# A change to a kernel

A Trainium2 kernel in Tile. Each change is traced through the code before it is run; then its result is given, and at the end why.

## The reference

~~~python
import numpy as np
import jax
import jax.numpy as jnp
def _softmax(x, axis=-1):
    return jax.nn.softmax(x, axis=axis)
def _gelu(x):
    return jax.nn.gelu(x, approximate=True)
def _silu(x):
    return jax.nn.silu(x)
def _sigmoid(x):
    return jax.nn.sigmoid(x)
def _layernorm(x, axis=-1, eps=1e-5):
    m = jnp.mean(x, axis=axis, keepdims=True)
    v = jnp.var(x, axis=axis, keepdims=True)
    return (x - m) / jnp.sqrt(v + eps)
def _scatter_add(tgt, idx, src, axis=0):
    return tgt.at[idx].add(src)
def _segment_sum(src, seg, n):
    return jax.ops.segment_sum(src, seg, n)
kernel_name = 'mk_adj_preln_d2_adj_256_2c36fb'
def setup_inputs(seed: int = 0):
    np.random.seed(seed)
    _w = jnp.asarray
    def _rec_inputs():
        import jax
        import jax.numpy as jnp
        _gk = jax.random.key(seed)
        x = -0.0005207 + 1.001 * jax.random.normal(jax.random.fold_in(_gk, 1), (16, 1024, 256), jnp.float32)
        _a = jax.random.bernoulli(jax.random.fold_in(_gk, 2), 0.015625, (16, 1024, 1024))
        _a = jnp.logical_or(_a, jnp.swapaxes(_a, -1, -2))
        _a = jnp.logical_or(_a, jnp.eye(1024, dtype=bool))
        adj = _a.astype(jnp.int32)
        return x, adj
    x, adj = _rec_inputs()
    def _L0_gnn_setup():
        import jax, jax.numpy as jnp
        import numpy as np
        B, N, D, H = (4, 2048, 256, 8)
        HD = D // H
        DFF = 4 * D
        EPS = 1e-05
        def layer_norm(x, gamma, beta):
            mu = jnp.mean(x, axis=-1, keepdims=True)
            var = jnp.mean(jnp.square(x - mu), axis=-1, keepdims=True)
            return (x - mu) * jax.lax.rsqrt(var + EPS) * gamma + beta
        key = jax.random.key(seed)
        ks = jax.random.split(key, 10)
        x = jax.random.normal(ks[0], (B, N, D), dtype=jnp.float32)
        adj = jax.random.randint(ks[1], (B, N, N), 0, 2).astype(jnp.int32)
        idx = jnp.arange(N)
        adj = adj.at[:, idx, idx].set(1)
        gamma1 = 1.0 + 0.02 * jax.random.normal(ks[2], (D,), dtype=jnp.float32)
        beta1 = 0.02 * jax.random.normal(ks[3], (D,), dtype=jnp.float32)
        gamma2 = 1.0 + 0.02 * jax.random.normal(ks[4], (D,), dtype=jnp.float32)
        beta2 = 0.02 * jax.random.normal(ks[5], (D,), dtype=jnp.float32)
        W1 = 0.02 * jax.random.normal(ks[6], (D, DFF), dtype=jnp.float32)
        b1 = 0.01 * jax.random.normal(ks[7], (DFF,), dtype=jnp.float32)
        W2 = 0.02 * jax.random.normal(ks[8], (DFF, D), dtype=jnp.float32)
        b2 = 0.01 * jax.random.normal(ks[9], (D,), dtype=jnp.float32)
        return {'x': x, 'adj_matrix': adj, 'gamma1': gamma1, 'beta1': beta1, 'gamma2': gamma2, 'beta2': beta2, 'W1': W1, 'b1': b1, 'W2': W2, 'b2': b2}
    _L0_gnn_all = _L0_gnn_setup()
    _L0_gnn_in = {k: v for k, v in _L0_gnn_all.items() if k in ('gamma1', 'beta1', 'gamma2', 'beta2', 'W1', 'b1', 'W2', 'b2', )}
    del _L0_gnn_all
    def _L1_gnn_setup():
        import jax, jax.numpy as jnp
        import numpy as np
        B, N, F_IN, F_OUT = (1, 8192, 256, 256)
        ALPHA = 0.2
        NEG_INF = -9000000000000000.0
        key = jax.random.key(seed)
        ks = jax.random.split(key, 8)
        feat = jax.random.normal(ks[0], (B, N, F_IN), dtype=jnp.float32)
        adj = jax.random.randint(ks[1], (B, N, N), 0, 2, dtype=jnp.int32)
        s = 1.414 * (6.0 / (F_IN + F_OUT)) ** 0.5
        W = jax.random.uniform(ks[2], (F_IN, F_OUT), minval=-s, maxval=s, dtype=jnp.float32)
        a_1 = jax.random.normal(ks[3], (F_OUT, 1), dtype=jnp.float32) * 0.1
        a_2 = jax.random.normal(ks[4], (F_OUT, 1), dtype=jnp.float32) * 0.1
        a_12 = jax.random.normal(ks[5], (F_OUT, F_OUT), dtype=jnp.float32) * (1.0 / F_OUT ** 0.5)
        W_1 = jax.random.uniform(ks[6], (F_IN, F_OUT), minval=-s, maxval=s, dtype=jnp.float32)
        W_2 = jax.random.uniform(ks[7], (F_IN, F_OUT), minval=-s, maxval=s, dtype=jnp.float32)
        return {'feat': feat, 'adj': adj, 'W': W, 'a_1': a_1, 'a_2': a_2, 'a_12': a_12, 'W_1': W_1, 'W_2': W_2}
    _L1_gnn_all = _L1_gnn_setup()
    _L1_gnn_in = {k: v for k, v in _L1_gnn_all.items() if k in ('W', 'a_1', 'a_2', 'a_12', 'W_1', 'W_2', )}
    del _L1_gnn_all
    return {
        "x": x,
        "adj": adj,
        "L0_gnn_gamma1": _L0_gnn_in["gamma1"],
        "L0_gnn_beta1": _L0_gnn_in["beta1"],
        "L0_gnn_gamma2": _L0_gnn_in["gamma2"],
        "L0_gnn_beta2": _L0_gnn_in["beta2"],
        "L0_gnn_W1": _L0_gnn_in["W1"],
        "L0_gnn_b1": _L0_gnn_in["b1"],
        "L0_gnn_W2": _L0_gnn_in["W2"],
        "L0_gnn_b2": _L0_gnn_in["b2"],
        "L1_gnn_W": _L1_gnn_in["W"],
        "L1_gnn_a_1": _L1_gnn_in["a_1"],
        "L1_gnn_a_2": _L1_gnn_in["a_2"],
        "L1_gnn_a_12": _L1_gnn_in["a_12"],
        "L1_gnn_W_1": _L1_gnn_in["W_1"],
        "L1_gnn_W_2": _L1_gnn_in["W_2"],
    }
def reference(x, adj, L0_gnn_gamma1, L0_gnn_beta1, L0_gnn_gamma2, L0_gnn_beta2, L0_gnn_W1, L0_gnn_b1, L0_gnn_W2, L0_gnn_b2, L1_gnn_W, L1_gnn_a_1, L1_gnn_a_2, L1_gnn_a_12, L1_gnn_W_1, L1_gnn_W_2):
    import jax
    import jax.numpy as jnp
    def _L0_gnn_ref(x, adj_matrix, gamma1, beta1, gamma2, beta2, W1, b1, W2, b2):
        import jax, jax.numpy as jnp
        import numpy as np
        B, N, D, H = (4, 2048, 256, 8)
        HD = D // H
        DFF = 4 * D
        EPS = 1e-05
        def layer_norm(x, gamma, beta):
            mu = jnp.mean(x, axis=-1, keepdims=True)
            var = jnp.mean(jnp.square(x - mu), axis=-1, keepdims=True)
            return (x - mu) * jax.lax.rsqrt(var + EPS) * gamma + beta
        b_, n_, d_ = x.shape
        normed = layer_norm(x, gamma1, beta1)
        qkv = normed.reshape(b_, n_, H, HD).transpose(0, 2, 1, 3)
        scale = 1.0 / jnp.sqrt(jnp.asarray(HD, dtype=x.dtype))
        scores = jnp.einsum('bhqd,bhkd->bhqk', qkv, qkv) * scale
        mask = adj_matrix[:, None, :, :] > 0
        masked = jnp.where(mask, scores, -jnp.inf)
        attn = jax.nn.softmax(masked, axis=-1)
        out = jnp.einsum('bhqk,bhkd->bhqd', attn, qkv)
        out = out.transpose(0, 2, 1, 3).reshape(b_, n_, d_)
        x = x + out
        y = layer_norm(x, gamma2, beta2)
        mlp = jax.nn.gelu(y @ W1 + b1, approximate=False) @ W2 + b2
        return x + mlp
    def _L1_gnn_ref(feat, adj, W, a_1, a_2, a_12, W_1, W_2):
        import jax, jax.numpy as jnp
        import numpy as np
        B, N, F_IN, F_OUT = (1, 8192, 256, 256)
        ALPHA = 0.2
        NEG_INF = -9000000000000000.0
        h = jnp.matmul(feat, W)
        Ax = jnp.matmul(h, a_1)
        Ay = jnp.matmul(h, a_2)
        A_xy = jnp.matmul(jnp.matmul(h, a_12), jnp.swapaxes(h, 1, 2))
        logits = jnp.swapaxes(Ax, 1, 2) + Ay + A_xy
        e = jax.nn.leaky_relu(logits, negative_slope=ALPHA)
        e = jnp.where(adj > 0, e, NEG_INF)
        attention = jax.nn.softmax(e, axis=-1)
        h_prime = jnp.matmul(attention, feat)
        h_out = jnp.matmul(feat, W_1) + jnp.matmul(h_prime, W_2)
        return jax.nn.elu(h_out)
    h = jnp.maximum(_layernorm(x, axis=-1), 0.0)
    x = x + _L0_gnn_ref(h, adj, L0_gnn_gamma1, L0_gnn_beta1, L0_gnn_gamma2, L0_gnn_beta2, L0_gnn_W1, L0_gnn_b1, L0_gnn_W2, L0_gnn_b2)
    h = jnp.maximum(_layernorm(x, axis=-1), 0.0)
    x = x + _L1_gnn_ref(h, adj, L1_gnn_W, L1_gnn_a_1, L1_gnn_a_2, L1_gnn_a_12, L1_gnn_W_1, L1_gnn_W_2)
    return x
~~~

## The kernel

This version passes the check below. Parts that the changes do not touch are left out, as marked.

~~~python
import math
from contextlib import ExitStack
import concourse.bass as bass
import concourse.tile as tile
from concourse import mybir
from concourse.masks import make_identity
from concourse._compat import with_exitstack
F32 = mybir.dt.float32
BF16 = mybir.dt.bfloat16
I32 = mybir.dt.int32
AF = mybir.ActivationFunctionType
ALU = mybir.AluOpType
P = 128
EPS = 1e-5
NEG = -(2.0**53)
ALPHA = 0.2
@with_exitstack
def general_path(
    ctx: ExitStack,
    tc: tile.TileContext,
    x: bass.AP,
    adj: bass.AP,
# ... lines 23 to 37 left out
):
    nc = tc.nc
    B, N, D = x.shape
    DFF = W1.shape[1]
    H, HD = 8, D // 8
    SLOT = 64
    NT = N // P
    NPAIR = H // 2
    DC = D // P
    FC = DFF // P
    QW = 512
    NQH = N // QW
    TPH = QW // P
    SCALE = 1.0 / math.sqrt(HD)
    const = ctx.enter_context(tc.tile_pool(name="const", bufs=1))
    xp = ctx.enter_context(tc.tile_pool(name="xp", bufs=2))
    adjp = ctx.enter_context(tc.tile_pool(name="adjp", bufs=2))
    mqp = ctx.enter_context(tc.tile_pool(name="mqp", bufs=NT + 2))
    mkp = ctx.enter_context(tc.tile_pool(name="mkp", bufs=NT))
    bigp = ctx.enter_context(tc.tile_pool(name="bigp", bufs=3))
    midp = ctx.enter_context(tc.tile_pool(name="midp", bufs=5))
    rowp = ctx.enter_context(tc.tile_pool(name="rowp", bufs=5))
    tmpp = ctx.enter_context(tc.tile_pool(name="tmpp", bufs=2))
    smallp = ctx.enter_context(tc.tile_pool(name="smallp", bufs=3))
    psc = ctx.enter_context(tc.tile_pool(name="psc", bufs=3, space=bass.MemoryType.PSUM))
    psm = ctx.enter_context(tc.tile_pool(name="psm", bufs=2, space=bass.MemoryType.PSUM))
    def sc_tile(name):
        return psc.tile([P, 2, QW], F32, tag="sc", name=name)
    def ps_tile(shape, name, dtype=F32):
        return psm.tile(shape, dtype, tag="ps", name=name)
    def load_x():
        xt = xp.tile([P, NT, D], F32, tag="x", name=f"x_{b}")
        nc.sync.dma_start(xt, x[bass.ds(bi, 1)].rearrange("o (t p) d -> p (o t) d", p=P))
        return xt
    def load_mask(t):
        a = adjp.tile([P, N], I32, tag="adj", name=f"adj_{b}_{t}")
        nc.sync.dma_start(a, adj[bass.ds(bi, 1), t * P : (t + 1) * P, :].rearrange("o p k -> p (o k)"))
        m = mqp.tile([P, N], BF16, tag="mq", name=f"mq_{b}_{t}")
        nc.vector.tensor_scalar(m, a, 0.0, NEG, op0=ALU.is_le, op1=ALU.mult)
        return m
    ident = const.tile([P, P], F32, name="ident")
    make_identity(nc, ident)
    identb = const.tile([P, P], BF16, name="identb")
    nc.vector.tensor_copy(identb, ident)
    mhalf = const.tile([P, NT], F32, name="mhalf")
    nc.gpsimd.memset(mhalf, -0.5)
    def broadcast_row(src, name):
        t = const.tile([P, D], F32, name=name)
        nc.scalar.dma_start(t, bass.AP(tensor=src.tensor, offset=src.offset, ap=[[0, P], [1, D]]))
        return t
    def columns(src, n, name):
        t = const.tile([P, n], F32, name=name)
        nc.scalar.dma_start(t, bass.AP(tensor=src.tensor, offset=src.offset, ap=[[1, P], [P, n]]))
        return t
    def weight(src, name):
        k, n = src.shape
        t = const.tile([P, k // P, n], F32, name=name)
        nc.scalar.dma_start(t, src.rearrange("(c p) n -> p c n", p=P))
        return t
# ... lines 97 to 105 left out
    w2 = weight(W2, "w2")
# ... lines 107 to 110 left out
    def norm_stats(src, nt, name):
        st = smallp.tile([P, nt, nc.vector.BN_STATS_DIM], F32, tag="st", name=f"st_{name}")
        mv = smallp.tile([P, nt, nc.vector.BN_AGGR_DIM], F32, tag="mv", name=f"mv_{name}")
        for t in range(nt):
            nc.vector.bn_stats(st[:, t, :], src[:, t, :])
            nc.vector.bn_aggr(mv[:, t, :], st[:, t, :])
        ve = smallp.tile([P, nt], F32, tag="ve", name=f"ve_{name}")
        nc.vector.tensor_scalar_add(ve, mv[:, :, 1], EPS)
        rs = smallp.tile([P, nt], F32, tag="rs", name=f"rs_{name}")
        nc.gpsimd.tensor_tensor(rs, ve, mhalf[:, :nt], op=ALU.pow)
        return mv, rs
    def normalize(dst, src, mv, rs, t):
        nc.vector.tensor_scalar(
            dst, src, mv[:, t, 0:1], rs[:, t : t + 1], op0=ALU.subtract, op1=ALU.mult
        )
    b = 0
    with tc.For_i(0, B, 1) as bi:
# ... lines 128 to 130 left out
        h = midp.tile([P, NT, D], F32, tag="mid", name=f"h_{b}")
# ... lines 132 to 134 left out
        va = bigp.tile([P, NT, H, SLOT], F32, tag="big", name=f"va_{b}")
# ... lines 136 to 138 left out
        kT = bigp.tile([P, NPAIR, N], F32, tag="big", name=f"kT_{b}")
        for t in range(NT):
            nrm = tmpp.tile([P, D], F32, tag="w1", bufs=4, name=f"nrm_{b}_{t}")
# ... lines 142 to 154 left out
        qT = bigp.tile([P, NPAIR, N], F32, tag="big", name=f"qT_{b}")
        for t in range(NT):
            mx = smallp.tile([P, H], F32, tag="mx", name=f"mx_{b}_{t}")
# ... lines 158 to 181 left out
            bad = smallp.tile([P, H], F32, tag="bad", name=f"bad_{b}_{t}")
            nc.vector.tensor_scalar(bad, mx, 1.0e23, 0.0, op0=ALU.mult, op1=ALU.mult)
            qa = tmpp.tile([P, H, SLOT], F32, tag="w2", name=f"qa_{b}_{t}")
# ... lines 185 to 193 left out
        for kt in range(NT):
# ... lines 195 to 197 left out
            m = mkp.tile([P, N], BF16, tag="mk", name=f"mk_{b}_{kt}")
            nc.scalar.copy(m, pt.rearrange("p t q -> p (t q)"))
            mk.append(m)
        def scores(pr, qh, kt):
            sc = sc_tile(f"s2_{b}_{pr}_{qh}_{kt}")
            qs = slice(qh * QW, (qh + 1) * QW)
            for j in range(2):
                nc.tensor.matmul(sc[:, j, :], identb, mk[kt][:, qs], start=True, stop=False)
            for j in range(2):
                r = j * SLOT
                nc.tensor.matmul(
                    sc[:, j, :],
                    kT[r : r + HD + 1, pr, kt * P : (kt + 1) * P],
                    qT[r : r + HD + 1, pr, qs],
                    start=False,
                    stop=True,
                )
            e = rowp.tile([P, 2, QW], F32, tag="row", name=f"e_{b}_{pr}_{qh}_{kt}")
            nc.scalar.activation(e, sc, AF.Exp, scale=SCALE)
            return e
        o_ps = {}
        def weigh(pr, qh, kt, e):
            if kt == 0:
                o_ps[pr, qh] = ps_tile([P, QW], f"o_{b}_{pr}_{qh}")
            o = o_ps[pr, qh]
            for j in range(2):
                nc.tensor.matmul(
                    o[j * SLOT : (j + 1) * SLOT, :],
                    va[:, kt, 2 * pr + j, :],
                    e[:, j, :],
                    start=(kt == 0),
                    stop=(kt == NT - 1),
                )
            if kt < NT - 1:
                return
            os = tmpp.tile([P, QW], F32, tag="w2", name=f"os_{b}_{pr}_{qh}")
            nc.vector.tensor_copy(os, o)
            pt = ps_tile([P, TPH, 2, SLOT], f"pto_{b}_{pr}_{qh}")
            for t in range(TPH):
                nc.tensor.transpose(
                    pt[:, t].rearrange("p j s -> p (j s)"), os[:, t * P : (t + 1) * P], ident
                )
            rl = smallp.tile([P, TPH, 2], F32, tag="rl", name=f"rl_{b}_{pr}_{qh}")
            nc.vector.reciprocal(rl, pt[:, :, :, HD])
            ot = tmpp.tile([P, TPH, 2, HD], F32, tag="w1", bufs=4, name=f"ot_{b}_{pr}_{qh}")
            nc.vector.tensor_mul(
                ot, pt[:, :, :, :HD], rl.unsqueeze(3).to_broadcast([P, TPH, 2, HD])
            )
            hs = h[:, qh * TPH : (qh + 1) * TPH, pr * 2 * HD : (pr + 1) * 2 * HD]
            nc.gpsimd.tensor_add(hs, hs, ot.rearrange("p t j d -> p t (j d)"))
        units = [(pr, qh, kt) for pr in range(NPAIR) for qh in range(NQH) for kt in range(NT)]
        before = None
# ... lines 250 to 256 left out
        for qh in range(NQH):
            y = rowp.tile([P, TPH, D], F32, tag="row", name=f"y_{b}_{qh}")
            yT = midp.tile([P, DC, QW], F32, tag="mid", name=f"yT_{b}_{qh}")
# ... lines 260 to 276 left out
            hid = bigp.tile([P, FC, QW], F32, tag="big", name=f"hid_{b}_{qh}")
# ... lines 278 to 291 left out
            for t in range(TPH):
                po = ps_tile([P, D], f"po_{b}_{qh}_{t}")
                for f in range(FC):
                    nc.tensor.matmul(
                        po,
                        hid[:, f, t * P : (t + 1) * P],
                        w2[:, f, :],
                        start=(f == 0),
                        stop=(f == FC - 1),
# ... lines 301 to 304 left out
        fT = midp.tile([P, DC, N], F32, tag="mid", name=f"fT_{b}")
        for qh in range(NQH):
            ft = rowp.tile([P, TPH, D], F32, tag="row", name=f"ft_{b}_{qh}")
            for t in range(TPH):
                normalize(ft[:, t, :], xt[:, qh * TPH + t, :], mv, rs, qh * TPH + t)
            for dc in range(DC):
                pt = ps_tile([P, TPH, P], f"ptf_{b}_{qh}_{dc}")
                for t in range(TPH):
                    nc.tensor.transpose(pt[:, t, :], ft[:, t, dc * P : (dc + 1) * P], ident)
# ... lines 314 to 316 left out
        hT = midp.tile([P, DC, N], F32, tag="mid", name=f"hT_{b}")
        tT = midp.tile([P, DC, N], F32, tag="mid", name=f"tT_{b}")
        def project(dst, wt, src, name, bias=None):
            for oc in range(DC):
                pp = sc_tile(f"{name}_{b}_{oc}")
                for dc in range(DC):
                    for qh in range(NQH):
                        nc.tensor.matmul(
                            pp[:, qh, :],
                            wt[:, dc, oc * P : (oc + 1) * P],
                            src[:, dc, qh * QW : (qh + 1) * QW],
                            start=(dc == 0),
                            stop=(dc == DC - 1),
                        )
                pf = pp.rearrange("p c q -> p (c q)")
                if bias is None:
                    nc.scalar.copy(dst[:, oc, :], pf)
                else:
                    nc.vector.tensor_scalar_add(dst[:, oc, :], pf, bias[:, oc : oc + 1])
        project(hT, wl, fT, "phT")
        project(tT, wa, hT, "ptT", a1c)
        pay = ps_tile([P, NT], f"pay_{b}")
        for t in range(NT):
            for dc in range(DC):
# ... lines 341 to 347 left out
        ay = smallp.tile([P, NT], F32, tag="ay", name=f"ay_{b}")
        nc.vector.tensor_copy(ay, pay)
        gw = midp.tile([P, NT, D], F32, tag="mid", name=f"gw_{b}")
        for t0 in range(0, NT, 2):
            pg = ps_tile([P, 2, D], f"pg_{b}_{t0}")
            for t in range(t0, t0 + 2):
                for dc in range(DC):
# ... lines 355 to 362 left out
        def logits(t):
# ... lines 364 to 373 left out
            e = rowp.tile([P, N], F32, tag="row", name=f"e1_{b}_{t}")
# ... lines 375 to 377 left out
            m1 = smallp.tile([P, 3], F32, tag="m1", name=f"m1_{b}_{t}")
            nc.vector.tensor_tensor_reduce(
                e, e, mq[t], 1.0, -3.0e38, op0=ALU.add, op1=ALU.max, accum_out=m1[:, 0:1]
            )
            nc.vector.scalar_tensor_tensor(e, e, ALPHA, e, op0=ALU.mult, op1=ALU.max)
# ... lines 383 to 386 left out
            l1 = smallp.tile([P, 2], F32, tag="l1", name=f"l1_{b}_{t}")
            nc.scalar.activation(e, e, AF.Exp, bias=m1[:, 2:3], accum_out=l1[:, 0:1])
            nc.vector.reciprocal(l1[:, 1:2], l1[:, 0:1])
            return e, l1
        def attend(t, e, l1):
            pt = sc_tile(f"ptp_{b}_{t}").rearrange("p c (k q) -> p (c k) q", q=P)
            for kt in range(NT):
                nc.tensor.transpose(pt[:, kt, :], e[:, kt * P : (kt + 1) * P], ident)
            pT = rowp.tile([P, NT, P], F32, tag="row", name=f"pT_{b}_{t}")
            nc.scalar.copy(pT[:, : NT // 2], pt[:, : NT // 2])
            nc.vector.tensor_copy(pT[:, NT // 2 :], pt[:, NT // 2 :])
            pf = ps_tile([P, D], f"pf_{b}_{t}")
            for dc in range(DC):
                nc.tensor.matmul(
# ... lines 401 to 406 left out
            z = tmpp.tile([P, D], F32, tag="w1", bufs=4, name=f"z_{b}_{t}")
            nc.scalar.copy(z, pf)
            pa = ps_tile([P, D], f"pa_{b}_{t}")
            for kt in range(NT):
                nc.tensor.matmul(
                    pa, pT[:, kt, :], gw[:, kt, :], start=(kt == 0), stop=(kt == NT - 1)
                )
            nc.vector.scalar_tensor_tensor(z, pa, l1[:, 1:2], z, op0=ALU.mult, op1=ALU.add)
            en = tmpp.tile([P, D], F32, tag="w1", bufs=4, name=f"en_{b}_{t}")
            nc.vector.tensor_scalar_min(en, z, 0.0)
            nc.scalar.activation(en, en, AF.Exp)
            nc.vector.tensor_scalar_add(en, en, -1.0)
            nc.vector.scalar_tensor_tensor(z, z, 0.0, en, op0=ALU.max, op1=ALU.add)
            nc.gpsimd.tensor_add(z, z, xt[:, t, :])
            nc.sync.dma_start(out[bass.ds(bi, 1), t * P : (t + 1) * P, :].rearrange("o p d -> p (o d)"), z)
        before = None
        for t in range(NT):
# ... lines 424 to 449 left out
):
    nc = tc.nc
    B, N, D = x.shape
    DFF = W1.shape[1]
    H, HD = 8, D // 8
    GH = 4
    NG = H // GH
    NT = N // P
    DC = D // P
    FC = DFF // P
    QW = 512
    NQH = N // QW
    TPH = QW // P
    CW = 256
    NCH = N // CW
    TPC = CW // P
    SCALE = 1.0 / math.sqrt(HD)
    pool = lambda name, bufs, **kw: ctx.enter_context(tc.tile_pool(name=name, bufs=bufs, **kw))
    const = pool("const", 1)
    xap = pool("xap", 2)
    xbp = pool("xbp", NT + 2)
    adjp = pool("adjp", 2)
    mqp = pool("mqp", 2)
    mkp = pool("mkp", 2)
    hp = pool("hp", 2)
    vp = pool("vp", 2)
    midp = pool("midp", 3)
    ep = pool("ep", 4)
    lp1 = pool("lp1", 2)
    tmpp = pool("tmpp", 2)
    smallp = pool("smallp", 3)
    psc = pool("psc", 1, space=bass.MemoryType.PSUM)
    pso = pool("pso", 1, space=bass.MemoryType.PSUM)
    psm = pool("psm", 2, space=bass.MemoryType.PSUM)
    def ps_tile(shape, name, dtype=F32):
        return psm.tile(shape, dtype, tag="ps", name=name)
    def load_mask(b, t, tag, bufs):
        m = mqp.tile([P, N], BF16, tag=tag, bufs=bufs, name=f"{tag}_{b}_{t}")
        for c in range(0, N, QW):
            a = adjp.tile([P, QW], I32, tag="adj", name=f"adj_{tag}_{b}_{t}_{c}")
            nc.sync.dma_start(a, adj[b, t * P : (t + 1) * P, c : c + QW])
            nc.vector.tensor_scalar(m[:, c : c + QW], a, 0.0, NEG, op0=ALU.is_le, op1=ALU.mult)
        return m
    ident = const.tile([P, P], F32, name="ident")
    make_identity(nc, ident)
    identb = const.tile([P, P], BF16, name="identb")
    nc.vector.tensor_copy(identb, ident)
    ones = const.tile([P, HD], F32, name="ones")
    nc.gpsimd.memset(ones, 1.0)
    mhalf = const.tile([P, NT], F32, name="mhalf")
    nc.gpsimd.memset(mhalf, -0.5)
    def broadcast_row(src, name):
        t = const.tile([P, D], F32, name=name)
        nc.scalar.dma_start(t, bass.AP(tensor=src.tensor, offset=src.offset, ap=[[0, P], [1, D]]))
        return t
    def columns(src, n, name):
        t = const.tile([P, n], F32, name=name)
        nc.scalar.dma_start(t, bass.AP(tensor=src.tensor, offset=src.offset, ap=[[1, P], [P, n]]))
        return t
    def weight(src, name, pad=0):
        k, n = src.shape
        t = const.tile([P, k // P, n + pad], F32, name=name)
        nc.scalar.dma_start(t[:, :, :n], src.rearrange("(c p) n -> p c n", p=P))
        return t
    g1 = broadcast_row(gamma1, "g1")
    be1 = broadcast_row(beta1, "be1")
# ... lines 516 to 521 left out
    w1 = weight(W1, "w1")
    w2 = weight(W2, "w2")
    wo1 = weight(W_1, "wo1")
    wo2 = weight(W_2, "wo2", pad=2)
    wm = const.tile([P, DC, D], F32, name="wm")
    w_a1 = const.tile([P, DC], F32, name="w_a1")
    def staged(src, name):
        t = ep.tile([P, DC, D], F32, tag="e", name=name)
        nc.scalar.dma_start(t, src.rearrange("(c p) n -> p c n", p=P))
        return t
    def transposed(src, name):
        dst = ep.tile([P, DC, D], F32, tag="e", name=name)
        for oc in range(DC):
            pt = ps_tile([P, DC, P], f"p_{name}_{oc}")
            for ic in range(DC):
                nc.tensor.transpose(pt[:, ic, :], src[:, ic, oc * P : (oc + 1) * P], ident)
            nc.vector.tensor_copy(dst[:, oc, :], pt.rearrange("p c q -> p (c q)"))
        return dst
    def product(dst, lhs, rhs, n, name):
        for oc in range(DC):
            pp = ps_tile([P, n], f"p_{name}_{oc}")
            for kc in range(DC):
                nc.tensor.matmul(
                    pp,
                    lhs[:, kc, oc * P : (oc + 1) * P],
                    rhs[:, kc, :n],
                    start=(kc == 0),
                    stop=(kc == DC - 1),
                )
            nc.vector.tensor_copy(dst[:, oc, :], pp)
    wT = transposed(staged(W, "wl"), "wT")
    waT = transposed(staged(a_12, "wa"), "waT")
    wb = ep.tile([P, DC, D], F32, tag="e", name="wb")
# ... lines 555 to 557 left out
    product(wo2[:, :, D : D + 1], wT, a2c.unsqueeze(2), 1, "w_a2")
    nc.gpsimd.memset(wo2[:, :, D + 1 : D + 2], 0.0)
    def norm_stats(srcs, name):
        nt = len(srcs)
        st = smallp.tile([P, nt, nc.vector.BN_STATS_DIM], F32, tag="st", name=f"st_{name}")
        mv = smallp.tile([P, nt, nc.vector.BN_AGGR_DIM], F32, tag="mv", name=f"mv_{name}")
        for t in range(nt):
            nc.vector.bn_stats(st[:, t, :], srcs[t])
            nc.vector.bn_aggr(mv[:, t, :], st[:, t, :])
        ve = smallp.tile([P, nt], F32, tag="ve", name=f"ve_{name}")
        nc.vector.tensor_scalar_add(ve, mv[:, :, 1], EPS)
        rs = smallp.tile([P, nt], F32, tag="rs", name=f"rs_{name}")
        nc.gpsimd.tensor_tensor(rs, ve, mhalf[:, :nt], op=ALU.pow)
        return mv, rs
    def normalize(dst, src, mv, rs, t):
        nc.vector.tensor_scalar(
            dst, src, mv[:, t, 0:1], rs[:, t : t + 1], op0=ALU.subtract, op1=ALU.mult
        )
    hs = {}
    def prologue(b, st):
        h = hs[b] = hp.tile([P, NT, D], F32, tag="h", name=f"h_{b}")
        for t0 in range(0, NT, TPC):
            xa = xap.tile([P, TPC, D], F32, tag="xa", name=f"xa_{b}_{t0}")
# ... lines 581 to 589 left out
        va = st["va"] = vp.tile([P, NT, D], F32, tag="va", name=f"va_{b}")
        kT = st["kT"] = vp.tile([P, NG, N], F32, tag="kT", name=f"kT_{b}")
        for t0 in range(0, NT, TPC):
            mv, rs = norm_stats([h[:, t0 + i, :] for i in range(TPC)], f"b{b}_{t0}")
            for i in range(TPC):
                t = t0 + i
                nrm = tmpp.tile([P, D], F32, tag="w1", bufs=4, name=f"nrm_{b}_{t}")
                normalize(nrm, h[:, t, :], mv, rs, i)
                nc.gpsimd.tensor_mul(nrm, nrm, g1)
                nc.gpsimd.tensor_add(va[:, t, :], nrm, be1)
            yield
            for i in range(TPC):
                t = t0 + i
                pt = ps_tile([P, NG, P], f"ptk_{b}_{t}")
                for g in range(NG):
                    nc.tensor.transpose(pt[:, g, :], va[:, t, g * P : (g + 1) * P], ident)
                nc.scalar.copy(kT[:, :, t * P : (t + 1) * P], pt)
            yield
    def turn_masks(b, qh, st):
        m = st[qh] = mkp.tile([P, NT, QW], BF16, tag="mk", name=f"mk_{b}_{qh}")
        ahead = load_mask(b, qh * TPH, "mqa", 2)
        for t in range(TPH):
            mq, ahead = ahead, None
            if t + 1 < TPH:
                ahead = load_mask(b, qh * TPH + t + 1, "mqa", 2)
            yield
            pt = ps_tile([P, NT, P], f"ptm_{b}_{qh}_{t}", BF16)
            for kt in range(NT):
                nc.tensor.transpose(pt[:, kt, :], mq[:, kt * P : (kt + 1) * P], identb)
            nc.scalar.copy(m[:, :, t * P : (t + 1) * P], pt)
    scored, summed = [], []
    def finish(b, qh, g, cs):
        h = hs[b]
        pts = []
        for n, c in cs:
            pt = ps_tile([P, TPH, P], f"pt{n}_{b}_{g}_{qh}")
            for t in range(TPH):
                nc.tensor.transpose(pt[:, t, :], c[:, t * P : (t + 1) * P], ident)
            pts.append(pt.rearrange("p t (j d) -> p t j d", d=HD))
        rl = smallp.tile([P, TPH, GH], F32, tag="rl", name=f"rl_{b}_{g}_{qh}")
        nc.vector.reciprocal(rl, pts[0][:, :, :, 0])
        ot = tmpp.tile([P, TPH, GH, HD], F32, tag="w2", bufs=3, name=f"ot_{b}_{g}_{qh}")
        nc.vector.tensor_mul(ot, pts[1], rl.unsqueeze(3).to_broadcast([P, TPH, GH, HD]))
        ho = h[:, qh * TPH : (qh + 1) * TPH, g * P : (g + 1) * P]
        nc.gpsimd.tensor_add(ho, ho, ot.rearrange("p t j d -> p t (j d)"))
    def attention(b, st):
        va, kT = st["va"], st["kT"]
        def scores(qh, g, kt):
            qs = slice(qh * QW, (qh + 1) * QW)
            sc = psc.tile([P, GH, QW], F32, tag="sc", name=f"s_{b}_{g}_{qh}_{kt}")
            for j in range(GH):
                r = slice(j * HD, (j + 1) * HD)
                nc.tensor.matmul(
                    sc[:, j, :],
                    kT[r, g, kt * P : (kt + 1) * P],
                    kT[r, g, qs],
                    start=True,
                    stop=True,
                )
            mb = st[qh][:, kt, :].unsqueeze(1).to_broadcast([P, 2, QW])
            es = []
            for i in range(2):
                e = ep.tile([P, 2, QW], F32, tag="e", name=f"e_{b}_{g}_{qh}_{kt}_{i}")
                nc.vector.tensor_tensor(e, sc[:, 2 * i : 2 * i + 2, :], mb, op=ALU.add)
                nc.scalar.activation(e, e, AF.Exp, scale=SCALE)
                es.append(e)
            return es
        acc = {}
        def weigh(qh, g, kt, es):
            if kt == 0:
                acc[g, qh] = [
                    pso.tile([P, QW], F32, tag=n, name=f"{n}_{b}_{g}_{qh}") for n in ("o", "den")
                ]
            o, den = acc[g, qh]
            for dst, lhs in (
                (o, [va[:, kt, (g * GH + j) * HD : (g * GH + j + 1) * HD] for j in range(GH)]),
                (den, [ones] * GH),
            ):
                for j in range(GH):
                    nc.tensor.matmul(
                        dst[j * HD : (j + 1) * HD, :],
                        lhs[j],
                        es[j // 2][:, j % 2, :],
                        start=(kt == 0),
                        stop=(kt == NT - 1),
                    )
            if kt < NT - 1:
                return
            cs = []
            for src, n in ((den, "ds"), (o, "os")):
                c = tmpp.tile([P, QW], F32, tag="w2", bufs=3, name=f"{n}_{b}_{g}_{qh}")
                (nc.vector.tensor_copy if n == "os" else nc.scalar.copy)(c, src)
                cs.append((n, c))
            summed.append((b, qh, g, cs))
        units = [(qh, g, kt) for qh in range(NQH) for g in range(NG) for kt in range(NT)]
        for u in units:
            es = scores(*u)
            while summed:
                finish(*summed.pop())
            while scored:
                f, args = scored.pop()
                f(*args)
            scored.append((weigh, (*u, es)))
            yield
    def close_attention():
        while scored:
            f, args = scored.pop()
            f(*args)
        yield
        while summed:
            finish(*summed.pop())
    def rest(b, tail):
        h = hs[b]
        xt = []
        for t in range(NT):
            xt.append(xbp.tile([P, D], F32, tag="xb", name=f"xb_{b}_{t}"))
            nc.sync.dma_start(xt[t], x[b, t * P : (t + 1) * P, :])
        def prepare(c):
            ts = range(c * TPC, (c + 1) * TPC)
            mv, rs = norm_stats([h[:, t, :] for t in ts], f"c{b}_{c}")
            y = tmpp.tile([P, TPC, D], F32, tag="y", name=f"y_{b}_{c}")
            for i, t in enumerate(ts):
                normalize(y[:, i, :], h[:, t, :], mv, rs, i)
                nc.gpsimd.tensor_add(h[:, t, :], h[:, t, :], b2r)
                nc.gpsimd.tensor_add(xt[t], xt[t], h[:, t, :])
            return y
        def turn(c, y):
            yT = tmpp.tile([P, DC, CW], F32, tag="yT", name=f"yT_{b}_{c}")
            pt = ps_tile([P, DC, CW], f"pty_{b}_{c}")
            for dc in range(DC):
                for i in range(TPC):
                    nc.tensor.transpose(
                        pt[:, dc, i * P : (i + 1) * P], y[:, i, dc * P : (dc + 1) * P], ident
                    )
            for dc in range(DC):
                nc.vector.tensor_scalar(
                    yT[:, dc, :],
                    pt[:, dc, :],
                    g2[:, dc : dc + 1],
                    be2[:, dc : dc + 1],
                    op0=ALU.mult,
                    op1=ALU.add,
                )
            return yT
        def expand(c, yT):
            hid = midp.tile([P, FC, CW], F32, tag="mid", name=f"hid_{b}_{c}")
            for f0 in range(0, FC, 2):
                ph = ps_tile([P, 2, CW], f"ph_{b}_{c}_{f0}")
                for i in range(2):
                    for dc in range(DC):
                        nc.tensor.matmul(
                            ph[:, i, :],
                            w1[:, dc, (f0 + i) * P : (f0 + i + 1) * P],
                            yT[:, dc, :],
                            start=(dc == 0),
                            stop=(dc == DC - 1),
                        )
                nc.vector.tensor_tensor(
                    hid[:, f0 : f0 + 2, :],
                    ph,
                    b1c[:, f0 : f0 + 2].unsqueeze(2).to_broadcast([P, 2, CW]),
                    op=ALU.add,
                )
                yield 1.75, True
            nc.scalar.activation(hid, hid, AF.Gelu)
            return hid
        def contract(c, hid):
            for i in range(TPC):
                t = c * TPC + i
                po = ps_tile([P, D], f"po_{b}_{t}")
                for f in range(FC):
                    nc.tensor.matmul(
                        po,
                        hid[:, f, i * P : (i + 1) * P],
                        w2[:, f, :],
                        start=(f == 0),
                        stop=(f == FC - 1),
                    )
                nc.vector.tensor_add(xt[t], po, xt[t])
                yield 3.5, True
        def prepare1(c):
            mv, rs = norm_stats(xt[c * TPC : (c + 1) * TPC], f"d{b}_{c}")
            ft = tmpp.tile([P, TPC, D], F32, tag="y", name=f"ft_{b}_{c}")
            for i in range(TPC):
                normalize(ft[:, i, :], xt[c * TPC + i], mv, rs, i)
            return ft
        def turn1(c, ft, fT):
            pt = ps_tile([P, DC, CW], f"ptf_{b}_{c}")
            for i in range(TPC):
                for dc in range(DC):
                    nc.tensor.transpose(
                        pt[:, dc, i * P : (i + 1) * P], ft[:, i, dc * P : (dc + 1) * P], ident
                    )
            nc.scalar.activation(fT[:, :, c * CW : (c + 1) * CW], pt, AF.Relu)
        def project(qh, fT, tT):
            for oc in range(DC):
                pp = ps_tile([P, QW], f"ptT_{b}_{oc}_{qh}")
                for dc in range(DC):
                    nc.tensor.matmul(
# ... lines 789 to 799 left out
                )
                yield 1.75, True
        def values(t, fT, gw):
            pg = ps_tile([P, D + 2], f"pg_{b}_{t}")
            for dc in range(DC):
                nc.tensor.matmul(
                    pg,
                    fT[:, dc, t * P : (t + 1) * P],
                    wo2[:, dc, :],
                    start=(dc == 0),
                    stop=(dc == DC - 1),
                )
            nc.scalar.copy(gw[:, t, :], pg)
            return 0.9, t % 2 == 1
        def logits(t, c, e):
            lg = ps_tile([P, QW], f"lg_{b}_{t}_{c}")
            for dc in range(DC):
                nc.tensor.matmul(
# ... lines 818 to 826 left out
        def soften(t, e, mq):
            m1 = smallp.tile([P, 3], F32, tag="m1", name=f"m1_{b}_{t}")
            nc.vector.tensor_tensor_reduce(
                e, e, mq, 1.0, -3.0e38, op0=ALU.add, op1=ALU.max, accum_out=m1[:, 0:1]
            )
            nc.vector.scalar_tensor_tensor(e, e, ALPHA, e, op0=ALU.mult, op1=ALU.max)
# ... lines 833 to 836 left out
            l1 = smallp.tile([P, 2], F32, tag="l1", name=f"l1_{b}_{t}")
            nc.scalar.activation(e, e, AF.Exp, bias=m1[:, 2:3], accum_out=l1[:, 0:1])
            nc.vector.reciprocal(l1[:, 1:2], l1[:, 0:1])
            return l1
        def turn_weights(t, e, half):
            pt = ps_tile([P, TPH, P], f"ptp_{b}_{t}_{half}")
            for i in range(TPH):
                k = half * TPH + i
                nc.tensor.transpose(pt[:, i, :], e[:, k * P : (k + 1) * P], ident)
            pT = lp1.tile([P, TPH, P], F32, tag="pT", bufs=3, name=f"pT_{b}_{t}_{half}")
            nc.scalar.copy(pT, pt)
            return pT
        def attend(t, pTs, l1):
            z = tmpp.tile([P, D], F32, tag="w1", bufs=4, name=f"z_{b}_{t}")
            pf = ps_tile([P, D], f"pf_{b}_{t}")
            for dc in range(DC):
                nc.tensor.matmul(
# ... lines 854 to 858 left out
                )
            nc.scalar.copy(z, pf)
            pa = ps_tile([P, D], f"pa_{b}_{t}")
            for kt in range(NT):
                nc.tensor.matmul(
# ... lines 864 to 868 left out
                )
            nc.vector.scalar_tensor_tensor(z, pa, l1[:, 1:2], z, op0=ALU.mult, op1=ALU.add)
            en = tmpp.tile([P, D], F32, tag="w1", bufs=4, name=f"en_{b}_{t}")
            nc.vector.tensor_scalar_min(en, z, 0.0)
            nc.scalar.activation(en, en, AF.Exp)
            nc.vector.tensor_scalar_add(en, en, -1.0)
            nc.vector.scalar_tensor_tensor(z, z, 0.0, en, op0=ALU.max, op1=ALU.add)
            nc.gpsimd.tensor_add(z, z, xt[t])
            nc.sync.dma_start(out[b, t * P : (t + 1) * P, :], z)
        y = {0: prepare(0), 1: prepare(1)}
        yield 0.0, True
        yT = {0: turn(0, y[0])}
        yield 0.5, True
        hid = {0: (yield from expand(0, yT[0]))}
        y[2] = prepare(2)
        yT[1] = turn(1, y[1])
        yield 0.5, True
        yield from tail()
        hid[1] = yield from expand(1, yT[1])
        y[3] = prepare(3)
        yT[2] = turn(2, y[2])
        yield 0.5, True
        yield from contract(0, hid[0])
        hid[2] = yield from expand(2, yT[2])
        yT[3] = turn(3, y[3])
        yield 0.5, True
        yield from contract(1, hid[1])
        ft = {0: prepare1(0)}
        hid[3] = yield from expand(3, yT[3])
        ft[1] = prepare1(1)
        yield from contract(2, hid[2])
        fT = midp.tile([P, DC, N], F32, tag="mid", name=f"fT_{b}")
        turn1(0, ft[0], fT)
        yield 0.5, False
        turn1(1, ft[1], fT)
        yield 0.5, True
        ft[2] = prepare1(2)
        yield from contract(3, hid[3])
        tT = midp.tile([P, DC, N], F32, tag="mid", name=f"tT_{b}")
        gw = midp.tile([P, NT, D + 2], F32, tag="gw", bufs=1, name=f"gw_{b}")
        ft[3] = prepare1(3)
        yield from project(0, fT, tT)
        turn1(2, ft[2], fT)
        yield 0.5, True
        for t in range(NT // 2):
            yield values(t, fT, gw)
        turn1(3, ft[3], fT)
        yield 0.5, True
        for t in range(NT // 2, NT - 2):
            yield values(t, fT, gw)
        yield from project(1, fT, tT)
        for t in range(NT - 2, NT):
            yield values(t, fT, gw)
        mq = load_mask(b, 0, "mqb", 3)
        before = None
        for t in range(NT):
            ahead = load_mask(b, t + 1, "mqb", 3) if t + 1 < NT else None
            e = lp1.tile([P, N], F32, tag="e1", name=f"e1_{b}_{t}")
            for c in range(NQH):
# ... lines 928 to 930 left out
            if before is not None:
                pTs = [turn_weights(before[0], before[1], i) for i in range(2)]
                yield 0.9, True
                attend(before[0], pTs, before[2])
                yield 4.4, True
            else:
                yield 0.0, True
            before = (t, e, l1)
            mq = ahead
        def tail():
            pTs = [turn_weights(before[0], before[1], i) for i in range(2)]
            yield 0.9, True
            attend(before[0], pTs, before[2])
            yield 4.4, True
        return tail
    B_US = 151.0
    def spread(pieces, n, start, end):
        yield start
        for i, _ in enumerate(pieces):
            yield start + (end - start) * (i + 1) / n
    states = [{} for _ in range(B + 1)]
    def stream_a():
        for b in range(B):
            yield from spread(attention(b, states[b]), 32, b, b + 1)
        yield from spread(close_attention(), 2, B, B + 0.05)
    def stream_b():
        tail = lambda: iter(())
        for b in range(B):
            done = 0.0
            place = b + 0.95
            yield place
            pieces = rest(b, tail)
            while True:
                try:
                    us, others = next(pieces)
                except StopIteration as end:
                    tail = end.value
                    break
                done += us
                if others:
                    place = b + 1 + done / B_US
                yield place
        for _ in tail():
            yield B + 1
    def stream_c():
        for b in range(B):
            yield from spread(prologue(b, states[b]), 12, b - 0.6, b - 0.05)
    def stream_m():
        for b in range(B):
            for qh in range(NQH):
                yield from spread(turn_masks(b, qh, states[b]), 4, b + 0.5 * qh - 0.4, b + 0.5 * qh - 0.03)
    streams = [stream_a(), stream_b(), stream_c(), stream_m()]
    places = [next(s, None) for s in streams]
    while any(p is not None for p in places):
        i = min((p, i) for i, p in enumerate(places) if p is not None)[1]
        places[i] = next(streams[i], None)
    last = None
    for i in nc.cur_bb.bb.instructions:
        if i.engine == mybir.EngineType.PE:
            if last is not None:
                tc.add_manual_dep(
# ... lines 992 to 999 left out
BOUND = 72.0
def kernel_body(tc, x, adj, gamma1, beta1, *rest):
    nc = tc.nc
    D = x.shape[2]
    with tc.tile_pool(name="bound", bufs=1) as pool:
        r = pool.tile([1, 2, D], F32, name="bound_rows")
        for i, src in enumerate((gamma1, beta1)):
            nc.sync.dma_start(
                r[:, i, :], bass.AP(tensor=src.tensor, offset=src.offset, ap=[[0, 1], [1, D]])
            )
        m = pool.tile([1, 2], F32, name="bound_max")
        nc.vector.tensor_reduce(
            m, r, axis=mybir.AxisListType.X, op=ALU.max, apply_absolute_value=True
        )
        s = pool.tile([1, 1], F32, name="bound_sum")
        nc.vector.tensor_scalar_mul(s, m[:, 1:2], math.sqrt(32.0))
        nc.vector.scalar_tensor_tensor(s, m[:, 0:1], 16.0, s, op0=ALU.mult, op1=ALU.add)
        flag = pool.tile([1, 1], I32, name="bounded")
        nc.vector.tensor_scalar(
# ... lines 1019 to 1025 left out
_INS = [
# ... lines 1027 to 1030 left out
def kernel(**inputs):
    import numpy as _np
    import concourse.bacc as _bacc
    import concourse.tile as _tile
    from concourse import mybir as _mybir
    from concourse.bass_utils import run_bass_kernel_spmd as _run
    nc = _bacc.Bacc("TRN2", target_bir_lowering=False, num_devices=1)
    arrays, args = {}, []
    for name in _INS:
        a = _np.ascontiguousarray(inputs[name])
        arrays[f"in_{name}_dram"] = a
        args.append(nc.dram_tensor(f"in_{name}_dram", a.shape, _mybir.dt.from_np(a.dtype), kind="ExternalInput").ap())
    shape = inputs["x"].shape
    args.append(nc.dram_tensor("out_0_dram", shape, _mybir.dt.float32, kind="ExternalOutput").ap())
    with _tile.TileContext(nc) as tc:
        kernel_body(tc, *args)
    r = _run(nc, [arrays], core_ids=[0])
    return r.results[0]["out_0_dram"]
~~~

## The check

Each version is built for the chip and then run in the instruction-level simulator with its race detector on. The run must end, and the outputs must be finite and agree with the reference within bounds. A version can fail by a data race, a semaphore race, a deadlock, NaN or inf, wrong values, a read of memory that it has not written, or a refusal by the build. The simulator fills memory that was never written with NaN and refuses most reads of bytes that still belong to an earlier tile. Tile gives a tile its slot at its first write; tiles of one tag take their slots in the order in which the code first writes them, while other ready work may be reordered; a deadlock over slots is found when the kernel is built.

## Change 1, to the kernel above

~~~diff
--- before.py
+++ after.py
@@ -475,12 +475,13 @@
     vp = pool("vp", 2)
     midp = pool("midp", 3)
     ep = pool("ep", 4)
+    accp = pool("accp", 1)
     lp1 = pool("lp1", 2)
     tmpp = pool("tmpp", 2)
     smallp = pool("smallp", 3)
     psc = pool("psc", 1, space=bass.MemoryType.PSUM)
     pso = pool("pso", 1, space=bass.MemoryType.PSUM)
-    psm = pool("psm", 2, space=bass.MemoryType.PSUM)
+    psm = pool("psm", 3, space=bass.MemoryType.PSUM)
     def ps_tile(shape, name, dtype=F32):
         return psm.tile(shape, dtype, tag="ps", name=name)
     def load_mask(b, t, tag, bufs):
@@ -617,11 +618,20 @@
             for kt in range(NT):
                 nc.tensor.transpose(pt[:, kt, :], mq[:, kt * P : (kt + 1) * P], identb)
             nc.scalar.copy(m[:, :, t * P : (t + 1) * P], pt)
-    scored, summed = [], []
-    def finish(b, qh, g, cs):
+    scored, weighed, totalled = [], [], []
+    def total(b, qh, g, os, acc):
+        den = ps_tile([P, QW], f"den_{b}_{g}_{qh}")
+        for j in range(GH):
+            nc.tensor.matmul(
+                den[j * HD : (j + 1) * HD, :], ones, acc[j // 2][:, j % 2, :], start=True, stop=True
+            )
+        ds = tmpp.tile([P, QW], F32, tag="w2", bufs=3, name=f"ds_{b}_{g}_{qh}")
+        nc.scalar.copy(ds, den)
+        totalled.append((b, qh, g, ds, os))
+    def finish(b, qh, g, ds, os):
         h = hs[b]
         pts = []
-        for n, c in cs:
+        for n, c in (("ds", ds), ("os", os)):
             pt = ps_tile([P, TPH, P], f"pt{n}_{b}_{g}_{qh}")
             for t in range(TPH):
                 nc.tensor.transpose(pt[:, t, :], c[:, t * P : (t + 1) * P], ident)
@@ -657,47 +667,48 @@
         acc = {}
         def weigh(qh, g, kt, es):
             if kt == 0:
-                acc[g, qh] = [
-                    pso.tile([P, QW], F32, tag=n, name=f"{n}_{b}_{g}_{qh}") for n in ("o", "den")
+                acc[g, qh] = pso.tile([P, QW], F32, tag="o", name=f"o_{b}_{g}_{qh}")
+            o = acc[g, qh]
+            for j in range(GH):
+                nc.tensor.matmul(
+                    o[j * HD : (j + 1) * HD, :],
+                    va[:, kt, (g * GH + j) * HD : (g * GH + j + 1) * HD],
+                    es[j // 2][:, j % 2, :],
+                    start=(kt == 0),
+                    stop=(kt == NT - 1),
+                )
+            if kt == NT - 1:
+                c = tmpp.tile([P, QW], F32, tag="w2", bufs=3, name=f"os_{b}_{g}_{qh}")
+                nc.vector.tensor_copy(c, o)
+                weighed.append((b, qh, g, c, sums.pop((g, qh))))
+        sums = {}
+        def add_up(qh, g, kt, es):
+            if kt == 0:
+                sums[g, qh] = [
+                    accp.tile([P, 2, QW], F32, tag=f"acc{i}", name=f"acc_{b}_{g}_{qh}_{i}")
+                    for i in range(2)
                 ]
-            o, den = acc[g, qh]
-            for dst, lhs in (
-                (o, [va[:, kt, (g * GH + j) * HD : (g * GH + j + 1) * HD] for j in range(GH)]),
-                (den, [ones] * GH),
-            ):
-                for j in range(GH):
-                    nc.tensor.matmul(
-                        dst[j * HD : (j + 1) * HD, :],
-                        lhs[j],
-                        es[j // 2][:, j % 2, :],
-                        start=(kt == 0),
-                        stop=(kt == NT - 1),
-                    )
-            if kt < NT - 1:
-                return
-            cs = []
-            for src, n in ((den, "ds"), (o, "os")):
-                c = tmpp.tile([P, QW], F32, tag="w2", bufs=3, name=f"{n}_{b}_{g}_{qh}")
-                (nc.vector.tensor_copy if n == "os" else nc.scalar.copy)(c, src)
-                cs.append((n, c))
-            summed.append((b, qh, g, cs))
+            for e, a in zip(es, sums[g, qh]):
+                nc.gpsimd.dma_start(a, e, accum_op=ALU.bypass if kt == 0 else ALU.add)
         units = [(qh, g, kt) for qh in range(NQH) for g in range(NG) for kt in range(NT)]
         for u in units:
             es = scores(*u)
-            while summed:
-                finish(*summed.pop())
-            while scored:
-                f, args = scored.pop()
-                f(*args)
+            go_on()
             scored.append((weigh, (*u, es)))
+            add_up(*u, es)
             yield
-    def close_attention():
-        while scored:
+    def go_on():
+        if totalled:
+            finish(*totalled.pop())
+        if weighed:
+            total(*weighed.pop())
+        if scored:
             f, args = scored.pop()
             f(*args)
-        yield
-        while summed:
-            finish(*summed.pop())
+    def close_attention():
+        for _ in range(3):
+            go_on()
+            yield
     def rest(b, tail):
         h = hs[b]
         xt = []
@@ -880,10 +891,10 @@
         yT = {0: turn(0, y[0])}
         yield 0.5, True
         hid = {0: (yield from expand(0, yT[0]))}
-        y[2] = prepare(2)
         yT[1] = turn(1, y[1])
         yield 0.5, True
         yield from tail()
+        y[2] = prepare(2)
         hid[1] = yield from expand(1, yT[1])
         y[3] = prepare(3)
         yT[2] = turn(2, y[2])
@@ -952,9 +963,9 @@
     def stream_a():
         for b in range(B):
             yield from spread(attention(b, states[b]), 32, b, b + 1)
-        yield from spread(close_attention(), 2, B, B + 0.05)
+        yield from spread(close_attention(), 3, B, B + 0.05)
     def stream_b():
-        tail = lambda: iter(())
+        tail = lambda: iter([(5.3, True)])
         for b in range(B):
             done = 0.0
             place = b + 0.95
~~~

### Trace

1. The hunks, in order.
 - Pools: `accp = pool("accp", 1)` is new in SBUF; `psm` goes from 2 to 3 buffers.
 - `finish` takes `ds, os`; the new `total` fills `den` (tag "ps") from `ones` and two SBUF sums, then copies it to `ds` (tag "w2").
 - `weigh` keeps only `o`; the `den` tag of `pso` goes. `add_up` accumulates `e` into `acc0`/`acc1` by DMA on the gpsimd queue.
 - `go_on` runs finish, total and weigh; `close_attention` runs it three times.
 - `rest`: `y[2] = prepare(2)` moves after `yield from tail()`.
 - Streams: the close has 3 pieces; the first tail yields `(5.3, True)`.

2. PSUM. `psc` is [P,4,512] F32, 8 KiB, 4 banks. `pso` now has one tag, 1 bank. `psm` has 3 slots of one bank; its largest tile is 2 KiB (`values` uses 258 columns). 4+1+3 = 8 banks, the whole of PSUM. It fits.

3. SBUF, bytes per partition, 32-byte padding.
 - Const: ident 512, identb 256, ones 128, mhalf 32, g1 and be1 2048, w1 and w2 16384, wo1 2048, wo2 2080, wm 2048, w_a1 32. The six left-out lines presumably hold b2r (1024) and five column tiles (160). Sum 26752.
 - xap 4096, xbp 10240, adjp 4096, mqp 4096+6144, mkp 16384, hp 16384, vp 32768, midp 24576+8256, ep 16384: running 170176.
 - accp 2 x 4096 = 8192: 178368. lp1 6144+8192: 192704. tmpp 4096+6144+4096+4096: 211136. smallp 3 x 288 = 864: 212000.
 - The Trainium skill gives about 208 KiB usable, roughly 212,800 bytes, so about 800 remain.
 - The "bound" pool holds 2048 plus three padded tiles, 2144. Whether its `with` is still open when the fast path starts lies in left-out lines of kernel_body. Open, the sum would be 214144, over by about 1,300. The printed lines do not settle it; it stays a risk.

4. Is the accumulating DMA legal? `nc.gpsimd.dma_start(a, e, accum_op=ALU.bypass if kt == 0 else ALU.add)` moves fp32 SBUF to fp32 SBUF, [P,2,512] on both sides. The Trainium skill ties per-element accumulation to the software-generated path from GpSimd, which is the queue used. No cast and no PSUM operand appear. A row is 1024 elements per partition, contiguous on both sides.

5. Are the accumulations ordered against each other? The skill warns that an accumulating DMA reads its destination and later writes it, and that one queue does not order two of them. For one group, kt=0 writes `acc0` plainly, kt=1 to 7 add. Each names the same tile as output, so Tile records a write-after-write edge and puts a completion wait between them. The first is a bypass, so fresh slot bytes are overwritten, not added to. The edge on `a` is what orders them.

6. The life of `e`. `ep` has 4 slots, two per unit. Unit 2 takes the slots of unit 0, whose accessors are the Vector add, the Exp, four `weigh` matmuls (issued in unit 1) and the DMA. All are emitted before unit 2's `scores`. The DMA is a recorded reader, so the slot is not released before its completion.

7. Can `accp` with one buffer lock up? At the group boundary:
 - unit 7 of group n: `add_up` with kt=7;
 - unit 0 of n+1: `go_on` runs weigh(kt=7), which appends `sums.pop(...)`; then `add_up` with kt=0 names a new `acc0`;
 - unit 1: `scores`, then `total(n)` reads the old `acc0`.
 The first write of the new tile stands in the code before the last read of the old one. Does the old read depend on the new write? `total(n)` needs the DMA of unit 7, a "ps" slot, and PE program order up to `scores` of unit 1. Those scores need `sc`, released by unit 0's Vector adds, and `e` slots of unit 7(n), released by weigh(7) and DMA 7. None needs the blocked DMA.
 The blocked DMA has no slot until `total(n)` is scheduled, and other ready work may pass it, on GpSimd too. Only PE instructions visibly get manual order edges. Unit 2's `e` does need that DMA, but `total(n)` is earlier on PE. The chain is acyclic, and old and new sums are distinct tiles, so bytes do not mix.

8. `total`. `ones` is [P,32], the right side `acc[j // 2][:, j % 2, :]` is [128,512], output rows 32j to 32j+31. Four matmuls with `start=True` each clear their own quadrant only; K is 128. All 128 rows of `den` are written before `nc.scalar.copy(ds, den)`. The Trainium skill describes the zero region as bank times written quadrants, so no group clears another's.

9. Names and lists. `sums` is defined after `weigh` in `attention`, but called only later. Key (g, qh) is popped once, after kt=7 was added. A group's weigh, total and finish fall in units 0, 1 and 2 of the next group, 8 units apart, so each list holds one entry. `finish` unpacks `(b, qh, g, ds, os)` in the appended order, and `pts[0]` is still the denominator.

10. "w2" with 3 slots: os, ds, ot per group, in this order. The next `os` comes 8 units later, after the transposes of the old one. "ps": `finish` holds two tiles of three, then Vector frees both. Neither waits on a later PE instruction.

11. `finish` is later by one unit. Is h read before it is written? The last group of batch b writes t=4 to 7. It is finished in unit 2 of batch b+1, place b+1+2/32 = b+1.0625; for the last batch in piece 3 of the close, place B+0.0333. `rest` starts at b+0.95 with prepare(0) and prepare(1), which read t=0 to 3. The last qh=0 group was finished in unit 18 of 32, near b+0.56.

12. `prepare(2)` reads t=4 and 5. `done` before it: 0.5 + 4 x 1.75 + 0.5 = 8.0. For b=0 the stub tail adds 5.3; for later b the real tail adds 0.9 + 4.4. Either way 13.3, place b+1+13.3/151 = b+1.0881, after 1.0625. At its former position, 7.5/151 = 0.0497, it would have preceded `finish`. The move and the 5.3 close this.

13. "y" has 2 slots: y[2] reuses y[0], turned already; y[3] reuses y[1], and turn(1) precedes it. `turn(2)` follows prepare(2). The stub tuple unpacks as `us, others`. The final `for _ in tail()` uses the returned function.

14. Values: eight fp32 additions of the same exponentials, then the same ones-product; only the summation order differs. No NaN source is added.

15. Weighing. The riskiest new access is the repeated accumulate into `acc0`/`acc1` with a single slot; it is closed by the recorded writes of `a` and by `total` standing earlier on PE than anything needing the new slot. The delayed `finish` is matched by the moved `prepare(2)`. What remains open is SBUF, about 800 bytes short of the limit with an unseen pool scope. The forecast is a pass, with a build refusal over space as the main alternative.

Verdict before the run: it passes the check (chance of passing: 74 in 100).

### Result

The version passed the check. It also gave the right result on a Trainium2 chip.

## Why change 1 passed

A near version gave wrong values:

~~~text
output 0 (16, 1024, 256): relative error 4.453e-02 (under 2e-2 is asked for); farthest at (0, 636, 213): 5.820425987243652 for 12.55746078491211
~~~

From that version to this one:

~~~diff
--- before.py
+++ after.py
@@ -966,5 +966,5 @@
         yield from spread(close_attention(), 3, B, B + 0.05)
     def stream_b():
-        tail = lambda: iter(())
+        tail = lambda: iter([(5.3, True)])
         for b in range(B):
             done = 0.0
~~~

The easiest place to break was the order between `finish` of a batch's last group (qh=1, g=1) and `y[2] = prepare(2)`. That `finish` adds attention into `h` for tiles 4 to 7, columns 128 to 255. It now runs in unit 2 of the next batch, at place b+1+2/32 = b+1.0625. `prepare(2)` reads `h` for tiles 4 and 5, and also adds them into `xt`.

Before it, `done` is 0.5 + 4 x 1.75 + 0.5 = 8.0. For b=0 the near version's `iter(())` adds nothing, so `prepare(2)` is emitted at 1+8.0/151 = 1.0530, ahead of `finish`. The stub `iter([(5.3, True)])` moves it to 1+13.3/151 = 1.0881. Later batches get 0.9 + 4.4 = 5.3 from the real tail.

The message fits: (0, 636, 213) lies in batch 0, tile 4 (rows 512 to 639), column 213 in g=1. Tile orders accesses by the order in which the code emits them, so an early read raises no race; it only yields values without that attention. The emission order comes from the code's `places` merge.

The trace in hindsight. The forecast was right. Steps 11 and 12 decided it: 1.0625 against 1.0881, with the stub's 5.3 named as what closes it.

Step 14 is false in "eight fp32 additions": kt=0 is `ALU.bypass`, so each accumulator takes seven adds after one copy.

Step 3 rested on unseen columns in the const pool and on the unseen scope of "bound"; its printed numbers recount to 212000. The pass settles that the build finds space, and that the single-slot `accp` of step 7 does not deadlock. The right result on the chip agrees with steps 4 and 5 on the accumulating DMA.

Step 15 ranks the accumulation as riskiest; the near version's run shows the emission order of `prepare(2)` breaking.

To carry over. When a pipeline stage is delayed in a kernel whose emission order comes from merged generators with time estimates, compute the place of the late writer and of each reader for the first, a middle and the last batch. An empty tail in the first batch shifts the reader earlier.
